# A change to a kernel

A Trainium2 kernel in raw Bass. Each change is traced through the code before it is run; then its result is given, and at the end why.

## The kernel

This version passes the check below. Parts that the changes do not touch are left out, as marked.

~~~python
import concourse.bass as bass
from concourse import mybir
from contextlib import ExitStack
F32 = mybir.dt.float32
BF16 = mybir.dt.bfloat16
I32 = mybir.dt.int32
U32 = mybir.dt.uint32
ALU = mybir.AluOpType
ACT = mybir.ActivationFunctionType
AX = mybir.AxisListType
P = 128
GRAPHS, N, D = 128, 64, 128
TOKENS = GRAPHS * N
NT = TOKENS // P
G = 4
NG = NT // G
GN = G * P
# ... lines 18 to 21 left out
NEG = -9.0e15
# ... lines 23 to 25 left out
TOPK = 2
LAYERS = 3
REGION = TOKENS + P
# ... lines 29 to 31 left out
        self.sem, self.names = sem, names.split()
    def upto(self, name, s):
        return s * len(self.names) + (self.names.index(name) + 1)
def wait(eng, steps, name, s):
    if type(s) is int and s < 0:
        return
    eng.wait_ge(steps.sem, steps.upto(name, s))
def alone(eng, c):
    eng.nop(nofuse=True)
def behind(at, n):
    return type(at.s) is not int or at.s >= n
class At:
    def __init__(self, i, j):
        self.i, self.j = i, j
        self.s = 2 * i + j if type(i) is int else (i * 2 + j if j >= 0 else i * 2 - (-j))
        self.b = j % 2
        k = j // 2
        self.half = i + k if type(i) is int or k >= 0 else i - (-k)
    def back(self, n):
        return self.s - n
def prev(at):
    return At(at.i, at.j - 1)
def tiles_of(experts):
    most = (TOKENS * TOPK - experts) // P + experts
# ... lines 56 to 58 left out
def program(nc, x, adj, gat_w, gat_wT, gat_a2, gate0_w, gate0_b, w1, b1, w2, b2,
            gnn_wT, w_ihT, w_hhT, b_ih, b_hh, gate1_w, gate1_b, w12, w3, out):
    with ExitStack() as ctx:
        def sb(name, shape, dt=F32):
            return ctx.enter_context(nc.sbuf_tensor(name, shape, dt))
# ... lines 64 to 66 left out
        c.result0 = nc.dram_tensor("result0", (TOPK * TOKENS + 2 * E0 * P, D), F32, kind="Internal").ap()
        c.result1 = nc.dram_tensor("result1", (TOPK * TOKENS + 2 * E1 * P, D), F32, kind="Internal").ap()
        c.x = sb("x_res", [P, NT, D])
        c.ident = sb("ident", [P, P])
        c.before = sb("before", [P, P], BF16)
        c.ones = sb("ones", [P, P], BF16)
        c.iota_e = sb("iota_e", [P, E1 + 1])
        c.region = sb("region", [P, E1 + 1])
        c.carry = sb("carry", [P, E1])
        c.ids = sb("ids", [P, TOPK, NT], I32)
        c.prob = sb("prob", [P, TOPK, NT])
        c.half_neg = sb("half_neg", [P, G])
        c.pad = sb("pad", [P, 2 * E1, ROW])
        c.iota_j = sb("iota_j", [P, PACK])
        c.digit = sb("digit", [P, PACK])
        c.tile_row = sb("tile_row", [1, tiles_of(E1)], I32)
        c.tile_words = sb("tile_words", [1, LEAD + words_of(E1) + PACK], I32)
        c.carry_i = sb("carry_i", [1, E1], I32)
        c.gnn_w = sb("gnn_w", [D, LAYERS * D])
        c.w_ih = sb("w_ih_sb", [D, 3 * D])
        c.w_hh = sb("w_hh_sb", [D, 3 * D])
        c.w_agg = sb("w_agg", [D, LAYERS, 3 * D])
        c.b_ih = sb("b_ih_sb", [D, 3])
        c.b_hh = sb("b_hh_sb", [D, 3])
        c.gate1_w = sb("gate1_w_sb", [D, E1])
        c.gate1_b = sb("gate1_b_sb", [P, E1])
        c.filled = ctx.enter_context(nc.semaphore("filled"))
        c.half_made = ctx.enter_context(nc.semaphore("half_made"))
        c.constants_made = ctx.enter_context(nc.semaphore("constants_made"))
        with ExitStack() as stage:
            up = stage.enter_context(nc.sbuf_tensor("w1_sb", [D, E0 * H0], F32))
            down = stage.enter_context(nc.sbuf_tensor("w2_sb", [P, E0 * H0], F32))
            up_b = stage.enter_context(nc.sbuf_tensor("b1_sb", [P, E0 * H0 // P], F32))
            down_b = stage.enter_context(nc.sbuf_tensor("b2_sb", [P, E0 * D], F32))
            weights, small_weights = ((up, w1), (down, w2)), (
                (up_b[:], b1), (down_b[:], b2.partition_broadcast(P)), (c.gnn_w[:], gnn_wT), (c.w_ih[:], w_ihT),
                (c.w_hh[:], w_hhT), (c.b_ih[:], b_ih), (c.b_hh[:], b_hh), (c.gate1_w[:], gate1_w),
                (c.gate1_b[:], gate1_b.partition_broadcast(P)))
            gat_and_routing(nc, c, x, adj, gat_w, gat_wT, gat_a2, gate0_w, gate0_b, weights, small_weights)
            experts(nc, c, 0, c.queue0, c.result0, E0, H0 // P, up, down, up_b, down_b)
        with ExitStack() as stage:
            up = stage.enter_context(nc.sbuf_tensor("w12_sb", [D, E1 * 2 * H1], F32))
            down = stage.enter_context(nc.sbuf_tensor("w3_sb", [P, E1 * H1], F32))
            gru_and_routing(nc, c, adj, ((up, w12), (down, w3)))
            experts(nc, c, 1, c.queue1, c.result1, E1, H1 // P, up, down, None, None)
        combine_out(nc, c, out)
class Shared:
    pass
def make_constants(pool, c):
    pool.memset(c.half_neg[:], -0.5).then_inc(c.half_made, 1)
    pool.memset(c.ident[:], 0.0).then_inc(c.filled, 1)
    pool.memset(c.before[:], 1.0).then_inc(c.filled, 1)
    pool.memset(c.ones[:], 1.0)
    for q in range(PACK):
        pool.memset(c.digit[:, q:q + 1], float(1 << (BITS * q)))
    pool.memset(c.tile_words[:], 0)
    pool.iota(c.iota_e[:], pattern=[[1, E1 + 1]], base=0, channel_multiplier=0,
              allow_small_or_imprecise_dtypes=True)
    pool.iota(c.region[:], pattern=[[REGION, E1 + 1]], base=0, channel_multiplier=0,
              allow_small_or_imprecise_dtypes=True)
    pool.iota(c.iota_j[:], pattern=[[1, PACK]], base=0, channel_multiplier=PACK,
              allow_small_or_imprecise_dtypes=True)
    for k in range(TOPK):
        pool.iota(c.ids[:, k, :], pattern=[[TOPK * P, NT]], base=k, channel_multiplier=TOPK)
    pool.wait_ge(c.filled, 2)
    pool.affine_select(out=c.ident[:], in_=c.ident[:], compare_op=ALU.not_equal, fill=1.0,
                       base=0, pattern=[[-1, P]], channel_multiplier=1)
    pool.affine_select(out=c.before[:], in_=c.before[:], compare_op=ALU.is_gt, fill=0.0,
                       base=0, pattern=[[1, P]], channel_multiplier=-1).then_inc(c.constants_made, 1)
    pool.memset(c.pad[:, :, 0:D], 0.0)
    pool.iota(c.pad[:, :, D:ROW].bitcast(I32), pattern=[[P, 2 * E1], [1, 1]],
              base=TOPK * TOKENS, channel_multiplier=1)
def bc(ap, n):
    return ap.unsqueeze(len(ap.shape)).to_broadcast([*ap.shape, n])
def norm_buffers(sb, name):
    m = Shared()
    m.stats = sb(name + "_stats", [P, G, 6])
    m.mv = sb(name + "_mv", [P, G, 2])
    m.vare = sb(name + "_vare", [P, G])
    m.minus_mean = sb(name + "_minus_mean", [P, G])
    m.rstd = sb(name + "_rstd", [P, G])
    m.shift = sb(name + "_shift", [P, G])
    return m
def statistics(v, c, m, V, Gs, at):
    statistics_1(v, c, m, V, at)
    statistics_2(v, c, m, V, at)
    statistics_3(v, c, m, V, Gs, at)
def statistics_1(v, c, m, V, at):
    alone(v, c)
    for t in range(G):
        last = v.bn_stats(m.stats[:, t, :], c.x[:, at.s * G + t, :])
    last.then_inc(V.sem, 1)
def statistics_2(v, c, m, V, at):
    wait(v, V, "stats", at.s)
    alone(v, c)
# ... lines 162 to 164 left out
def statistics_3(v, c, m, V, Gs, at):
    wait(v, V, "agg", at.s)
    wait(v, Gs, "shift", at.back(1))
    v.tensor_scalar(m.minus_mean[:], m.mv[:, :, 0], -1.0, None, ALU.mult)
    v.tensor_scalar(m.vare[:], m.mv[:, :, 1], EPS, None, ALU.add).then_inc(V.sem, 1)
def rstd_and_shift(pool, c, m, V, Gs, A, at):
    wait(pool, V, "vare", at.s)
    wait(pool, A, "normed", at.back(1))
    pool.tensor_tensor(m.rstd[:], m.vare[:], c.half_neg[:], ALU.pow).then_inc(Gs.sem, 1)
    wait(pool, Gs, "rstd", at.s)
    pool.tensor_tensor(m.shift[:], m.minus_mean[:], m.rstd[:], ALU.mult).then_inc(Gs.sem, 1)
def normalise(act, c, m, Gs, A, dst, at):
    wait(act, Gs, "shift", at.s)
    for t in range(G):
        last = act.activation(dst[:, t, 0:D], c.x[:, at.s * G + t, :], ACT.Identity,
# ... lines 180 to 190 left out
def route_best(v, c, r, V, at, experts_n):
    s, b = at.s, at.b
    wait(v, V, "scores", s)
    alone(v, c)
# ... lines 195 to 198 left out
    alone(v, c)
# ... lines 200 to 202 left out
def route_hot(v, c, r, V, QR, at, experts_n):
    s, b = at.s, at.b
    wait(v, V, "where", s)
    v.tensor_copy(r.wheref[:], r.where[:, :, 0:TOPK]).then_inc(V.sem, 1)
    wait(v, V, "wheref", s)
    iota = c.iota_e[:, None, 0:experts_n].to_broadcast([P, G, experts_n])
    for k in range(TOPK):
        v.tensor_tensor(r.hot[k][b][:], iota, bc(r.wheref[:, :, k], experts_n), ALU.is_equal).then_inc(V.sem, 1)
    wait(v, V, "hot1", s)
    wait(v, QR, "ranked", at.back(2))
# ... lines 213 to 216 left out
def route_ranks(v, c, r, V, Q, at, experts_n):
# ... lines 218 to 220 left out
    wait(v, V, "carried", at.back(1))
# ... lines 222 to 225 left out
    for k in range(TOPK):
        v.tensor_tensor(r.pick[k][:], r.hot[k][b][:], r.rank[:], ALU.mult).then_inc(r.picked, 1)
def route_slots(v, r, V, A, at):
    s, b = at.s, at.b
    for k in range(TOPK):
        v.wait_ge(r.picked, s * TOPK + (k + 1))
# ... lines 232 to 234 left out
    if A:
        wait(v, A, "p1", at.back(1))
    v.tensor_tensor(r.gap[:], r.top[b][:, :, 1], r.top[b][:, :, 0], ALU.subtract).then_inc(V.sem, 1)
def route_vector_3(v, c, r, V, A, at):
# ... lines 239 to 242 left out
    v.reciprocal(c.prob[:, 0, bass.ds(s * G, G)], r.den[:]).then_inc(V.sem, 1)
    wait(v, V, "p0", s)
    v.tensor_tensor(c.prob[:, 1, bass.ds(s * G, G)], r.egap[:], c.prob[:, 0, bass.ds(s * G, G)],
                    ALU.mult).then_inc(V.sem, 1)
def route_tensor(pe, c, r, V, VR, Q, at, experts_n):
    wait(pe, V, "both", at.s)
    wait(pe, VR, "carried", at.back(1))
# ... lines 250 to 255 left out
def route_buffers(sb, pb, sem, prefix, experts_n):
# ... lines 257 to 260 left out
    r.wheref = sb(prefix + "wheref", [P, G, TOPK])
    r.hot = [[sb(prefix + f"hot{k}_{b}", [P, G, experts_n]) for b in range(2)] for k in range(TOPK)]
    r.both = [sb(prefix + f"both{b}", [P, G, experts_n], BF16) for b in range(2)]
    r.rank = sb(prefix + "rank", [P, G, experts_n])
    r.pick = [sb(prefix + f"pick{k}", [P, G, experts_n]) for k in range(TOPK)]
    r.slotf = sb(prefix + "slotf", [P, TOPK, G])
    r.slots = [sb(prefix + f"slots{b}", [P, TOPK, G], U32) for b in range(2)]
# ... lines 268 to 270 left out
    r.rows = [[sb(prefix + f"rows{k}_{b}", [P, G, ROW]) for b in range(2)] for k in range(TOPK)]
# ... lines 272 to 274 left out
def queue_rows(pool, c, r, V, A, queue, at, first=0, last=TOPK * G):
    wait(pool, V, "slots", at.s)
    wait(pool, A, "rows_copied", at.s)
    alone(pool, c)
    for k, t in [divmod(m, G) for m in range(first, last)]:
        pool.indirect_dma_start(
            out=queue, out_offset=bass.IndirectOffsetOnAxis(ap=r.slots[at.b][:, k, t:t + 1], axis=0),
            in_=r.rows[k][at.b][:, t, :], in_offset=None).then_inc(r.queued[at.b], 16)
def five_deep(eng, body):
    def step(i, j):
        groups = [At(i, j - lag) for lag in range(5)]
        if type(i) is int:
            groups = [g if 0 <= g.s < NG else None for g in groups]
# ... lines 288 to 290 left out
    with eng.Fori(3, NG // 2) as i:
        step(i, 0)
        step(i, 1)
    for n in range(4):
        step(NG // 2, n)
def table_buffers(sb, sem, experts_n):
    b = Shared()
    b.held = sb("t_held", [P, experts_n])
    b.held_i = sb("t_held_i", [P, experts_n], I32)
    b.count_i = sb("t_count_i", [P, experts_n], I32)
# ... lines 301 to 303 left out
    b.base = sb("t_base", [P, experts_n + 1])
# ... lines 305 to 308 left out
    b.row_i = sb("t_row_i", [P, PACK], I32)
    b.word = sb("t_word", [P, 1])
    b.word_i = sb("t_word_i", [P, 1], I32)
# ... lines 312 to 317 left out
def tile_table(v, c, b, experts_n):
# ... lines 319 to 333 left out
    link(v.tensor_tensor_scan(b.upto[:, 1:experts_n + 1], b.unit[:], b.count[:], 0.0, ALU.mult, ALU.add))
    link(v.scalar_tensor_tensor(out=b.base[:], in0=b.upto[:], scalar=-float(P),
                                in1=c.region[:, 0:experts_n + 1], op0=ALU.mult, op1=ALU.add))
    link(v.tensor_tensor(b.passed[:], each(b.upto[:, 1:experts_n + 1], experts_n), bc(c.iota_j[:], experts_n),
                         ALU.is_le))
    link(v.tensor_reduce(b.expert[:], b.passed[:], AX.X, ALU.add))
    link(v.tensor_tensor(b.is_it[:], each(c.iota_e[:, 0:experts_n + 1], experts_n + 1),
                         bc(b.expert[:], experts_n + 1), ALU.is_equal))
    link(v.tensor_tensor(b.is_it[:], b.is_it[:], each(b.base[:], experts_n + 1), ALU.mult))
    link(v.tensor_reduce(b.row[:], b.is_it[:], AX.X, ALU.add))
    link(v.scalar_tensor_tensor(out=b.row_i[:], in0=c.iota_j[:], scalar=float(P), in1=b.row[:],
                                op0=ALU.mult, op1=ALU.add))
    link(v.tensor_scalar(b.expert[:], b.expert[:], float(experts_n - 1), None, ALU.min))
    link(v.tensor_tensor(b.expert[:], b.expert[:], c.digit[:], ALU.mult))
    link(v.tensor_reduce(b.word[:], b.expert[:], AX.X, ALU.add))
    v.tensor_copy(b.word_i[:], b.word[:]).then_inc(b.made, 1)
def write_table(eng, c, b, experts_n):
    words = words_of(experts_n)
    eng.wait_ge(b.made, 1)
    eng.dma_start(c.tile_row[0:1, 0:words * PACK].rearrange("o (w q) -> o w q", q=PACK),
                  b.row_i[0:words, :]).then_inc(b.written, 16)
    eng.dma_start(c.tile_words[0:1, LEAD:LEAD + words].rearrange("o (w q) -> o w q", q=1),
                  b.word_i[0:words, :]).then_inc(b.written, 16)
def pad_queues(eng, c, b, queue, experts_n, half):
    per = experts_n // 2
    first = experts_n * REGION + half * per * P
    eng.dma_start(queue[first:first + per * P, :].rearrange("(u p) r -> p u r", p=P),
                  c.pad[:, experts_n + half * per:experts_n + (half + 1) * per, :]).then_inc(b.padded[half], 16)
    eng.wait_ge(b.carry_made, 1)
    for e in range(half, experts_n, 2):
        at = eng.value_load(c.carry_i[0:1, e:e + 1], min_val=e * REGION, max_val=e * REGION + TOKENS)
        eng.dma_start(queue[bass.ds(at, P), :], c.pad[:, e, :]).then_inc(b.padded[half], 16)
def wait_table(sp, b, experts_n):
    for half in range(2):
        sp.wait_ge(b.padded[half], 16 * (experts_n // 2 + 1))
    sp.wait_ge(b.written, 16 * 2)
def load_share(sp, weights, s, loaded):
    for dst, src in weights:
        share = dst.shape[1] // NG
        sp.dma_start(dst[:, bass.ds(s * share, share)], src[:, bass.ds(s * share, share)]).then_inc(loaded, 16)
def gat_and_routing(nc, c, x, adj, gat_w, gat_wT, gat_a2, gate_w, gate_b, weights, small_weights):
    with ExitStack() as ctx:
        def sb(name, shape, dt=F32):
            return ctx.enter_context(nc.sbuf_tensor("a_" + name, shape, dt))
        def pb(name, shape, dt=F32):
            return ctx.enter_context(nc.psum_tensor("a_" + name, shape, dt))
        def sem(name):
            return ctx.enter_context(nc.semaphore("a_" + name))
        w_sb = sb("w", [D, D + 1])
        wT_sb = sb("wT", [D, D])
        a2_sb = sb("a2", [D, 2])
# ... lines 385 to 391 stand in the diff
        xnT = sb("xnT", [P, GN])
        h = [sb(f"h{b}", [P, G, D + 1]) for b in range(2)]
        e = sb("e", [P, G, N])
        rowmax = sb("rowmax", [P, G])
        pbd = sb("pbd", [P, G, P])
        rowsum = sb("rowsum", [P, G])
        rinv = sb("rinv", [P, G])
        pT = sb("pT", [P, GN])
        z = sb("z", [P, G, D])
        zmin = sb("zmin", [P, G, D])
        zexp = sb("zexp", [P, G, D])
        act_warm = sb("act_warm", [P, 1])
        xz = sb("xz", [P, G, D])
        rT = sb("rT", [P, GN])
        r = route_buffers(sb, pb, sem, "r_", E0)
        table = table_buffers(sb, sem, E0)
        ps_t = pb("ps_t", [P, GN])
        ps_h = pb("ps_h", [P, 2, GN])
        ps_s = pb("ps_s", [P, G * N])
        ps_p = pb("ps_p", [P, GN])
        ps_o = pb("ps_o", [P, GN])
        ps_r = pb("ps_r", [P, GN])
        ps_q = pb("ps_q", [P, GN])
        r.ps_score = ps_q[:, 0:G * E0]
# ... lines 416 to 422 stand in the diff
        AN1, AN2 = (Steps(sem(f"a_norm{k}"), "normed") for k in (1, 2))
        VM = Steps(sem("v_mask"), "neg")
        VA = Steps(sem("v_attend"), "e lrelu masked max centred sum rinv")
        VU = Steps(sem("v_update"), "z zmin xz x1")
        VS = Steps(sem("v_scores"), "ids scores top where wheref hot0 hot1 both")
        VK = Steps(sem("v_ranks"), "ranked carried slot0 slot1 slots gap")
        VP = Steps(sem("v_weights"), "den p0 p1")
        AX1, AH1 = Steps(sem("a_turned"), "xnT"), Steps(sem("a_h"), "h")
        AA, AZ = Steps(sem("a_attend"), "exp pT"), Steps(sem("a_update"), "zexp")
        AR1, AR2 = Steps(sem("a_rows"), "rT rows_copied"), Steps(sem("a_weights"), "gap_exp")
        QX, QA = Steps(sem("q_project"), "turned h s"), Steps(sem("q_attend"), "probs_turned mixed")
        QR1, QR2 = Steps(sem("q_route"), "turned scored"), Steps(sem("q_ranks"), "ranked")
# ... lines 435 to 467 stand in the diff
                sp.wait_ge(r.queued[b], 16 * TOPK * G * (NG // 2))
        @block.gpsimd
        def _(pool):
            make_constants(pool, c)
            def body(g0, g1, g2, g3, g4):
                if g4:
                    queue_rows(pool, c, r, VK, AR1, c.queue0, g4, 0, 3)
                if g0:
                    rstd_and_shift(pool, c, norm1, VN1, GN1, AN1, g0)
                if g4:
                    queue_rows(pool, c, r, VK, AR1, c.queue0, g4, 3, 5)
                if g2:
                    rstd_and_shift(pool, c, norm2, VN2, GN2, AN2, g2)
                if g4:
                    queue_rows(pool, c, r, VK, AR1, c.queue0, g4, 5, 8)
            five_deep(pool, body)
        @block.vector
        def _(v):
            v.wait_ge(c.constants_made, 1)
            v.tensor_copy(c.carry[:], c.region[:, 0:E1])
            v.memset(pbd[:], 0.0)
            def finish_weights():
                v.wait_ge(ready, 1)
                v.tensor_copy(w_sb[:, D:D + 1], ps_t[:, 0:1])
                v.tensor_copy(wa2_wide[:], ps_t[:, 1:2].to_broadcast([D, N])).then_inc(ready, 1)
            def body(g0, g1, g2, g3, g4):
                if g2:
                    xs = c.x[:, bass.ds(g2.s * G, G), :]
                    wait(v, QA, "mixed", g2.s)
                    wait(v, VA, "rinv", g2.s)
# ... lines 498 to 504 stand in the diff
                    v.tensor_scalar(zmin[:], z[:], 0.0, None, ALU.min).then_inc(VU.sem, 1)
                if g0:
                    statistics_2(v, c, norm1, VN1, g0)
                if g2:
                    v.scalar_tensor_tensor(out=xz[:], in0=z[:], scalar=0.0, in1=xs,
                                           op0=ALU.max, op1=ALU.add).then_inc(VU.sem, 1)
                if g0:
                    statistics_3(v, c, norm1, VN1, GN1, g0)
                    if type(g0.s) is int and g0.s == 0:
                        finish_weights()
                if g2:
                    wait(v, VU, "xz", g2.s)
                    wait(v, AZ, "zexp", g2.s)
                    v.scalar_tensor_tensor(out=xs, in0=zexp[:], scalar=-1.0, in1=xz[:],
                                           op0=ALU.add, op1=ALU.add).then_inc(VU.sem, 1)
                if g1:
                    wait(v, AH1, "h", g1.s)
                    wait(v, QX, "s", g1.s)
                    wait(v, AA, "exp", g1.back(1))
                    v.tensor_tensor(e[:], ps_s[:].rearrange("p (t n) -> p t n", t=G), bc(h[g1.b][:, :, D], N),
                                    ALU.add).then_inc(VA.sem, 1)
                if g2:
                    wait(v, VU, "x1", g2.s)
                    statistics_1(v, c, norm2, VN2, g2)
                if g1:
                    wait(v, VA, "e", g1.s)
                    v.scalar_tensor_tensor(out=e[:], in0=e[:], scalar=0.2, in1=e[:], op0=ALU.mult,
                                           op1=ALU.max).then_inc(VA.sem, 1)
                if g2:
                    statistics_2(v, c, norm2, VN2, g2)
                if g1:
                    wait(v, VA, "lrelu", g1.s)
                    wait(v, VM, "neg", g1.s)
                    v.tensor_tensor(e[:], e[:], neg[:], ALU.add).then_inc(VA.sem, 1)
                if g2:
                    statistics_3(v, c, norm2, VN2, GN2, g2)
                if g1:
# ... lines 542 to 548 stand in the diff
                if g3:
                    if behind(g3, 2):
                        v.wait_ge(r.queued[g3.b], 16 * TOPK * G * g3.half)
                    for k in range(TOPK):
                        last = v.tensor_copy(r.rows[k][g3.b][:, :, D:ROW].bitcast(I32),
                                             c.ids[:, k, bass.ds(g3.s * G, G)].unsqueeze(2))
                    last.then_inc(VS.sem, 1)
                    route_scores(v, r, VS, QR1, g3, E0, gb_sb[:])
                    route_best(v, c, r, VS, g3, E0)
                    route_hot(v, c, r, VS, QR2, g3, E0)
                if g1:
                    wait(v, AA, "exp", g1.s)
                    v.tensor_reduce(rowsum[:], pbd[:], AX.X, ALU.add).then_inc(VA.sem, 1)
                    wait(v, VA, "sum", g1.s)
                    v.reciprocal(rinv[:], rowsum[:]).then_inc(VA.sem, 1)
                if g4:
                    route_vector_3(v, c, r, VP, AR2, g4)
                if g3:
                    route_ranks(v, c, r, VK, QR2, g3, E0)
# ... lines 568 to 571 left out
        def _(act):
# ... lines 573 to 575 left out
            def body(g0, g1, g2, g3, g4):
# ... lines 577 to 579 left out
                if g3:
                    wait(act, QR1, "turned", g3.s)
                    act.activation(rT[:], ps_r[:], ACT.Copy).then_inc(AR1.sem, 1)
                    if behind(g3, 2):
                        act.wait_ge(r.queued[g3.b], 16 * TOPK * G * g3.half)
                    wait(act, AN2, "normed", g3.s)
                    for k in range(TOPK):
                        last = act.activation(r.rows[k][g3.b][:, :, 0:D], xn2[:], ACT.Copy)
                    last.then_inc(AR1.sem, 1)
                if g1:
                    wait(act, VA, "centred", g1.s)
                    for q in range(2):
                        rows = slice(q * N, (q + 1) * N)
                        last = act.activation(pbd[rows, :, q * N:(q + 1) * N], e[rows, :, :], ACT.Exp)
                    last.then_inc(AA.sem, 1)
                if g0:
                    wait(act, QX, "turned", g0.back(1))
                    normalise(act, c, norm1, GN1, AN1, xn, g0)
# ... lines 598 to 600 left out
                if g0:
                    wait(act, QX, "turned", g0.s)
                    act.activation(xnT[:], ps_t[:], ACT.Copy).then_inc(AX1.sem, 1)
                if g2:
                    wait(act, AR1, "rows_copied", g2.back(1))
                    normalise(act, c, norm2, GN2, AN2, xn2, g2)
                if g0:
                    wait(act, QX, "h", g0.s)
                    act.activation(h[g0.b][:].rearrange("p (b j) d -> p b (j d)", b=2), ps_h[:, :, 0:2 * (D + 1)],
# ... lines 610 to 620 left out
        def _(pe):
# ... lines 622 to 625 left out
            def body(g0, g1, g2, g3, g4):
                if g3:
                    wait(pe, AN2, "normed", g3.s)
                    wait(pe, AR1, "rT", g3.back(1))
# ... lines 630 to 633 left out
                    wait(pe, VK, "carried", g3.back(1))
# ... lines 635 to 638 left out
                if g1:
                    wait(pe, AA, "exp", g1.s)
                    wait(pe, AA, "pT", g1.back(1))
# ... lines 642 to 644 left out
                if g0:
                    wait(pe, AN1, "normed", g0.s)
                    wait(pe, AX1, "xnT", g0.back(1))
# ... lines 648 to 652 left out
                if g1:
                    wait(pe, AA, "pT", g1.s)
                    wait(pe, VU, "z", g1.back(1))
# ... lines 656 to 659 left out
                if g0:
                    wait(pe, AX1, "xnT", g0.s)
                    wait(pe, AH1, "h", g0.back(1))
# ... lines 663 to 666 left out
                if g0:
                    wait(pe, VA, "e", g0.back(1))
                    for q in range(2):
                        last = pe.matmul(ps_s[q * N:(q + 1) * N, :], wa2_wide[:],
# ... lines 671 to 675 left out
            wait(pe, AX1, "xnT", NG - 1)
            wait(pe, AA, "pT", NG - 1)
            wait(pe, VU, "z", NG - 1)
# ... lines 679 to 682 left out
def gru_and_routing(nc, c, adj, weights):
    pairs, layers = NG // 2, LAYERS
    with ExitStack() as ctx:
        def sb(name, shape, dt=F32):
            return ctx.enter_context(nc.sbuf_tensor("g_" + name, shape, dt))
        def pb(name, shape, dt=F32):
            return ctx.enter_context(nc.psum_tensor("g_" + name, shape, dt))
        def sem(name):
            return ctx.enter_context(nc.semaphore("g_" + name))
        two = range(2)
        bsum = sb("bsum", [D, 3])
        y = [sb(f"y{b}", [P, G, TOPK, D]) for b in two]
        adj_sb = [sb(f"adj{b}", [P, G, N], I32) for b in two]
# ... lines 696 to 698 left out
        state = [[sb(f"state{l}_{b}", [D, GN]) for b in two] for l in range(layers + 1)]
        tok = [sb(f"tok{b}", [P, G, D]) for b in two]
        agg = [sb(f"agg{b}", [D, GN]) for b in two]
        rg = [sb(f"rg{b}", [D, GN]) for b in two]
        zg = [sb(f"zg{b}", [D, GN]) for b in two]
        cand = [sb(f"cand{b}", [D, GN]) for b in two]
        new = [sb(f"new{b}", [D, GN]) for b in two]
        rT = sb("rT", [P, GN])
        r = route_buffers(sb, pb, sem, "q_", E1)
        table = table_buffers(sb, sem, E1)
        ps_r, ps_z = pb("ps_r", [P, GN]), pb("ps_z", [P, GN])
        ps_n = [pb(f"ps_n{b}", [P, GN]) for b in two]
        ps_hn = [pb(f"ps_hn{b}", [P, GN]) for b in two]
        ps_m = pb("ps_m", [P, GN])
        ps_q = pb("ps_q", [P, GN])
# ... lines 714 to 717 left out
        next_loaded = sem("next_weights_loaded")
        arrived = [sem(f"arrived{b}") for b in two]
# ... lines 720 to 730 left out
        QT1, QT2, QT3, QT4 = (Steps(sem(f"q_tail{k}"), n) for k, n in enumerate(("back", "turned", "scored", "ranked")))
# ... lines 732 to 734 left out
        block = ctx.enter_context(nc.Block())
        def run_steps(eng, body):
# ... lines 737 to 739 left out
            with eng.Fori(2, pairs - 1) as n:
# ... lines 741 to 745 left out
        def after(eng, s, u, back=0):
            if type(u) is int and u - back < 0:
                return
            eng.wait_ge(s, u + (1 - back))
        def after_step(eng, steps, name, u, back=0):
            if type(u) is int and u - back < 0:
                return
            eng.wait_ge(steps.sem, u * 5 + (steps.names.index(name) + 1 - 5 * back))
        def group(n, b):
            return At(n, b)
        @block.sync
        def _(sp):
            def load(at):
                if type(at.s) is not int or at.s >= 2:
                    sp.wait_ge(arrived[at.b], 32 * at.half)
                    alone(sp, c)
                    wait(sp, VH, "x2", at.back(2))
                    alone(sp, c)
                    wait(sp, VE, "edges", at.back(2))
                    alone(sp, c)
                sp.dma_start(y[at.b][:], results_of(c.result0, at.s)).then_inc(arrived[at.b], 16)
                sp.dma_start(adj_sb[at.b][:], adj[bass.ds(at.s * GN, GN), :]
                             .rearrange("(t p) d -> p t d", p=P)).then_inc(arrived[at.b], 16)
                if behind(at, 2):
                    load_share(sp, weights, at.back(2), next_loaded)
            load(At(0, 0))
            load(At(0, 1))
            with sp.Fori(1, pairs) as i:
                load(At(i, 0))
                load(At(i, 1))
            for s in (NG - 2, NG - 1):
                load_share(sp, weights, s, next_loaded)
            sp.wait_ge(next_loaded, 16 * NG * len(weights))
            pad_queues(sp, c, table, c.queue1, E1, 0)
            wait_table(sp, table, E1)
            for b in two:
                sp.wait_ge(r.queued[b], 16 * TOPK * G * pairs)
# ... lines 783 to 804 left out
        def _(pe):
# ... lines 806 to 847 left out
            def tail_turn(at):
                wait(pe, AT0, "normed", at.s)
                for t in range(G):
                    last = pe.transpose(ps_rows[at.b][:, t * P:(t + 1) * P], r.rows[0][at.b][:, t, 0:D], c.ident[:])
# ... lines 852 to 858 left out
            def body(n, has_head, has_run, has_tail):
# ... lines 860 to 863 left out
                if has_tail:
                    if has_run:
                        wait(pe, AH, "state", At(n, 1).s)
# ... lines 867 to 907 left out
        def _(act):
# ... lines 909 to 928 left out
            def tail_rows(at):
                wait(act, QT2, "turned", at.s)
                wait(act, QT3, "scored", at.back(1))
                act.activation(rT[:], ps_rows[at.b][:], ACT.Copy).then_inc(AT1.sem, 1)
                act.activation(r.rows[1][at.b][:, :, 0:D], r.rows[0][at.b][:, :, 0:D], ACT.Copy).then_inc(AT1.sem, 1)
            def tail_probs(at):
                wait(act, VK, "gap", at.s)
                act.activation(c.prob[:, 0, bass.ds(at.s * G, G)], r.gap[:], ACT.Sigmoid, scale=-1.0).then_inc(AT2.sem, 1)
                act.activation(c.prob[:, 1, bass.ds(at.s * G, G)], r.gap[:], ACT.Sigmoid).then_inc(AT2.sem, 1)
# ... lines 938 to 940 left out
            def norm_tail(at):
                if type(at.s) is not int or at.s >= 2:
                    act.wait_ge(r.queued[at.b], 16 * TOPK * G * at.half)
                normalise(act, c, tail_norm, GT, AT0, r.rows[0][at.b], at)
            def norm_head(at):
                wait(act, QH, "turned", at.back(1))
# ... lines 947 to 987 left out
        def _(v):
# ... lines 989 to 992 left out
            def gates_1(n, l, b):
                u = u_of(n, l, b)
                after(v, s_r, u)
                v.scalar_tensor_tensor(out=cand[b][:], in0=ps_hn[b][:], scalar=c.b_hh[:, 2:3], in1=rg[b][:],
                                       op0=ALU.add, op1=ALU.mult).then_inc(VR.sem, 1)
                after_step(v, VR, "reset", u)
                v.tensor_tensor(cand[b][:], ps_n[b][:], cand[b][:], ALU.add).then_inc(VR.sem, 1)
            def gates_2(n, l, b):
# ... lines 1001 to 1004 left out
                v.tensor_tensor(rg[b][:], rg[b][:], zg[b][:], ALU.mult).then_inc(VR.sem, 1)
                after_step(v, VR, "scaled", u)
                if l == layers - 1:
                    if type(n) is not int or n >= 1:
                        wait(v, QT1, "back", group(n - 1, b).s)
                v.tensor_tensor(state[l + 1][b][:], rg[b][:], new[b][:], ALU.add).then_inc(VR.sem, 1)
            def add_result(at, k):
                v.wait_ge(arrived[at.b], 32 * at.half + 32)
# ... lines 1013 to 1020 left out
            def make_edges(at):
                v.wait_ge(arrived[at.b], 32 * at.half + 32)
                for q in two:
                    rows = slice(q * N, (q + 1) * N)
                    last = v.tensor_scalar(edges[at.b][rows, :, q * N:(q + 1) * N], adj_sb[at.b][rows, :, :], 0.0,
                                           None, ALU.not_equal)
                last.then_inc(VE.sem, 1)
            def tail_1(at):
                wait(v, QT1, "back", at.s)
                xs = c.x[:, bass.ds(at.s * G, G), :]
# ... lines 1031 to 1034 left out
            def tail_ids(at):
                if type(at.s) is not int or at.s >= 2:
                    v.wait_ge(r.queued[at.b], 16 * TOPK * G * at.half)
                for k in range(TOPK):
                    last = v.tensor_copy(r.rows[k][at.b][:, :, D:ROW].bitcast(I32),
                                         c.ids[:, k, bass.ds(at.s * G, G)].unsqueeze(2))
# ... lines 1041 to 1076 left out
class Pair:
# ... lines 1078 to 1080 left out
    def done(self, back=0):
        return self.s + (1 - back) if back <= 1 else self.s - (back - 1)
    def first(self, n):
        return type(self.i) is int and self.s < n
def experts(nc, c, layer, queue, result, experts_n, chunks, up, down, up_b, down_b):
# ... lines 1086 to 1088 left out
    with ExitStack() as ctx:
        def sb(name, shape, dt=F32):
            return ctx.enter_context(nc.sbuf_tensor(f"e{layer}_" + name, shape, dt))
        def pb(name, shape, dt=F32):
            return ctx.enter_context(nc.psum_tensor(f"e{layer}_" + name, shape, dt))
        def sem(name):
            return ctx.enter_context(nc.semaphore(f"e{layer}_" + name))
# ... lines 1096 to 1105 left out
        arrived = [sem(f"arrived{k}") for k in range(held_pairs)]
# ... lines 1107 to 1110 left out
        def steps(eng, body, first_word=0, words=0):
            held = []
            def step(i, k):
                now, at_up, at_down = (Pair(i, k - lag) for lag in (0, up_lag, down_lag))
                if words and k == 0:
                    at = i * (UNROLL * PAIR // PACK) + first_word
                    held[:] = nc.values_load_multi_w_load_instructions(
                        c.tile_words[0:1, bass.ds(at, words)], engines=[eng.engine], min_val=0,
# ... lines 1119 to 1128 left out
            with eng.Fori(1, pairs // UNROLL) as i:
# ... lines 1130 to 1133 left out
        block = ctx.enter_context(nc.Block())
        @block.sync
        def _(sp):
            def load(p, rows):
                if not p.first(held_pairs):
                    sp.wait_ge(ids_copied, p.done(held_pairs))
                    alone(sp, c)
                for t in range(PAIR):
                    sp.dma_start(xq[p.k % held_pairs][:, t, :], queue[bass.ds(rows[t], P), :]
                                 ).then_inc(arrived[p.k % held_pairs], 16)
            def some(i, first, last):
                for k in range(first, last, 2):
                    at = i * (UNROLL * PAIR) + k * PAIR
                    rows = nc.values_load_multi_w_load_instructions(
                        c.tile_row[0:1, bass.ds(at, 2 * PAIR)], engines=[sp.engine], min_val=0,
                        max_val=experts_n * (REGION + P) - P,
                        skip_runtime_bounds_check_because="the table holds rows of the queue only")[1]
                    load(Pair(i, k), rows[0:PAIR])
                    load(Pair(i, k + 1), rows[PAIR:2 * PAIR])
            some(0, 0, UNROLL)
            with sp.Fori(1, pairs // UNROLL) as i:
# ... lines 1155 to 1157 left out
        def _(pool):
            def body(now, at_up, at_down, expert_of):
                if at_down:
                    pool.wait_ge(y_copied, at_down.done())
                    alone(pool, c)
                    for t in range(PAIR):
                        pool.indirect_dma_start(
                            out=result, out_offset=bass.IndirectOffsetOnAxis(ap=ids[at_down.k][:, t, :].bitcast(U32), axis=0),
# ... lines 1166 to 1170 left out
        def _(pe):
            def body(now, at_up, at_down, expert_of):
                if now:
                    b = now.k % 2
                    pe.wait_ge(arrived[now.k % held_pairs], now.i * (16 * PAIR * 2) + 16 * PAIR * (now.k // held_pairs + 1))
                    if not now.first(2):
# ... lines 1177 to 1180 left out
                if at_up:
# ... lines 1182 to 1184 left out
                    if not at_up.first(2):
# ... lines 1186 to 1194 left out
                if at_down:
# ... lines 1196 to 1200 left out
                    if not at_down.first(2):
                        pe.wait_ge(y_copied, at_down.done(2))
                    for t in range(PAIR):
                        e = expert_of(down_lag, t)
                        for q in range(chunks):
                            last = pe.matmul(ps_y[b][:, t * D:(t + 1) * D], hT[at_down.k % 4][:, t, q * P:(q + 1) * P],
                                             down[:, bass.ds(e * (chunks * P) + q * P, P)],
# ... lines 1208 to 1211 left out
        def _(act):
# ... lines 1213 to 1216 left out
            def relu_body(now, at_up, at_down, expert_of):
                if now:
                    turned_out(now)
                if at_up:
                    act.wait_ge(h_made, at_up.done())
                    if not at_up.first(4):
                        act.wait_ge(y_made, at_up.done(4))
                    e = expert_of(up_lag, 0)
                    for q in range(chunks):
                        cols = slice(q * P, (q + 1) * P)
                        last = act.activation(hT[at_up.k % 4][:, 0, cols], ps_h[at_up.k % 2][:, 0, cols], ACT.Relu,
                                              bias=up_b[:, bass.ds(e * chunks + q, 1)])
# ... lines 1229 to 1244 left out
        def _(v):
            def begin(now, expert_of):
                v.wait_ge(x_turned, now.done())
                if not now.first(UNROLL):
                    v.wait_ge(sent[now.k], now.i * (16 * PAIR))
                v.tensor_copy(ids[now.k][:], xq[now.k % held_pairs][:, :, D:ROW]).then_inc(ids_copied, 1)
                for t in range(PAIR):
                    last = v.tensor_copy(up_of[now.k % 4][:, t, :], up[:, bass.ds(expert_of(0, t) * wide, wide)])
                last.then_inc(up_copied, 1)
            def relu_body(now, at_up, at_down, expert_of):
                if now:
                    begin(now, expert_of)
                if at_up:
                    v.wait_ge(h_made, at_up.done())
                    e = expert_of(up_lag, 1)
                    for q in range(chunks):
                        cols = slice(q * P, (q + 1) * P)
                        last = v.tensor_scalar(hT[at_up.k % 4][:, 1, cols], ps_h[at_up.k % 2][:, 1, cols],
                                               up_b[:, bass.ds(e * chunks + q, 1)], 0.0, ALU.add, ALU.max)
                    last.then_inc(hT_vec, 1)
                if at_down:
                    v.wait_ge(y_made, at_down.done())
                    for t in range(PAIR):
                        e = expert_of(down_lag, t)
                        last = v.tensor_tensor(y[at_down.k][:, t, :], ps_y[at_down.k % 2][:, t * D:(t + 1) * D],
                                               down_b[:, bass.ds(e * D, D)], ALU.add)
                    last.then_inc(y_copied, 1)
            def gated_body(now, at_up, at_down, expert_of):
                if now:
                    begin(now, expert_of)
                if at_up:
                    v.wait_ge(gate_made, at_up.done())
                    v.tensor_tensor(hT[at_up.k % 4][:], ps_h[at_up.k % 2][:, :, H1:2 * H1], gate[at_up.k % 4][:],
                                    ALU.mult).then_inc(hT_vec, 1)
# ... lines 1279 to 1282 left out
def combine(v, c, y, t, k, g):
    tile = g * G + t
    return v.scalar_tensor_tensor(out=c.x[:, tile, :], in0=y[:, t, k, :],
                                  scalar=c.prob[:, k, bass.ds(tile, 1)], in1=c.x[:, tile, :],
                                  op0=ALU.mult, op1=ALU.add)
def results_of(result, s):
    return result[bass.ds(s * (TOPK * GN), TOPK * GN), :].rearrange("(t p k) d -> p t k d", p=P, k=TOPK)
def combine_out(nc, c, out):
    buffers = 4
    with ExitStack() as ctx:
        def sem(name):
            return ctx.enter_context(nc.semaphore("o_" + name))
        y = [ctx.enter_context(nc.sbuf_tensor(f"o_y{b}", [P, G, TOPK, D], F32)) for b in range(buffers)]
        arrived = [sem(f"arrived{b}") for b in range(buffers)]
        scaled, first_added, added, stored = sem("scaled"), sem("first_added"), sem("added"), sem("stored")
        block = ctx.enter_context(nc.Block())
        @block.sync
        def _(sp):
            def load(s, b):
                sp.dma_start(y[b][:], results_of(c.result1, s)).then_inc(arrived[b], 16)
            def store(s):
                sp.wait_ge(added, s + 1)
                alone(sp, c)
                sp.dma_start(out[bass.ds(s * GN, GN), :].rearrange("(t p) d -> p t d", p=P),
                             c.x[:, bass.ds(s * G, G), :]).then_inc(stored, 16)
            for s in range(buffers):
                load(s, s)
            with sp.Fori(0, NG // buffers - 1) as i:
                for b in range(buffers):
                    store(i * buffers + b)
                    load(i * buffers + (b + buffers), b)
            for s in range(NG - buffers, NG):
                store(s)
            sp.wait_ge(stored, 16 * NG)
        @block.scalar
        def _(act):
            with act.Fori(0, NG // buffers) as i:
                for b in range(buffers):
                    act.wait_ge(arrived[b], (i + 1) * 16)
                    for t in range(G):
                        last = act.activation(y[b][:, t, 1, :], y[b][:, t, 1, :], ACT.Copy,
                                              scale=c.prob[:, 1, bass.ds((i * buffers + b) * G + t, 1)])
                    last.then_inc(scaled, 1)
        @block.vector
        def _(v):
            with v.Fori(0, NG // buffers) as i:
                for b in range(buffers):
                    s = i * buffers + b
                    v.wait_ge(arrived[b], (i + 1) * 16)
# ... lines 1332 to 1336 left out
                    xs = c.x[:, bass.ds(s * G, G), :]
                    v.tensor_tensor(xs, y[b][:, :, 1, :], xs, ALU.add).then_inc(added, 1)
def lay_out(x, adj, L0_gnn_W, L0_gnn_a, L0_ffn_Wg, L0_ffn_bg, L0_ffn_W1, L0_ffn_b1, L0_ffn_W2, L0_ffn_b2,
# ... lines 1340 to 1342 left out
    a = {
        "x": x.reshape(TOKENS, D),
        "adj": adj.reshape(TOKENS, N),
# ... lines 1346 to 1365 left out
def kernel(**inputs):
# ... lines 1367 to 1373 left out
    args.append(nc.dram_tensor("out", (TOKENS, D), F32, kind="ExternalOutput").ap())
    program(nc, *args)
    r = run_bass_kernel_spmd(nc, [arrays], core_ids=[0])
    return r.results[0]["out"].reshape(GRAPHS, N, D)
~~~

## The check

Each version is built for the chip and then run in the instruction-level simulator with its race detector on. The run must end, and the outputs must be finite and agree with the reference within bounds. A version can fail by a data race, a semaphore race, a deadlock, NaN or inf, wrong values, a read of memory that it has not written, or a refusal by the build. The simulator fills memory that was never written with NaN and refuses most reads of bytes that still belong to an earlier tile.

## Change 1, to the kernel above

~~~diff
--- before.py
+++ after.py
@@ -385,7 +385,7 @@
         wa2_wide = sb("wa2_wide", [D, N])
         gw_sb = sb("gw", [D, E0])
         gb_sb = sb("gb", [P, E0])
-        adj_sb = [sb(f"adj{b}", [P, G, N], I32) for b in range(2)]
+        adj_sb = sb("adj", [P, NT, N], I32)
         neg = sb("neg", [P, G, N])
         norm1, norm2 = norm_buffers(sb, "norm1"), norm_buffers(sb, "norm2")
         xn, xn2 = sb("xn", [P, G, D]), sb("xn2", [P, G, D])
@@ -416,7 +416,7 @@
         r.ps_rank = ps_q[:, G * E0:G * E0 + (G + 1) * E0]
         loaded, next_loaded = sem("weights_loaded"), sem("next_weights_loaded")
         small_loaded, product_made = sem("small_weights_loaded"), sem("product_made")
-        arrived = [sem(f"arrived{b}") for b in range(2)]
+        arrived, here = [sem(f"arrived{s}") for s in range(NG)], sem("here")
         ready = sem("weights_ready")
         VN1, VN2 = (Steps(sem(f"v_norm{k}"), "stats agg vare") for k in (1, 2))
         GN1, GN2 = (Steps(sem(f"g_norm{k}"), "rstd shift") for k in (1, 2))
@@ -435,33 +435,26 @@
         block = ctx.enter_context(nc.Block())
         @block.sync
         def _(sp):
-            def load(at, first):
-                if not first:
-                    sp.wait_ge(arrived[at.b], 32 * at.half)
-                    alone(sp, c)
-                    wait(sp, VM, "neg", at.back(2))
-                    alone(sp, c)
-                rows = x[bass.ds(at.s * GN, GN), :]
-                sp.dma_start(c.x[:, bass.ds(at.s * G, G), :],
-                             rows.rearrange("(t p) d -> p t d", p=P)).then_inc(arrived[at.b], 16)
-                sp.dma_start(adj_sb[at.b][:], adj[bass.ds(at.s * GN, GN), :]
-                             .rearrange("(t p) d -> p t d", p=P)).then_inc(arrived[at.b], 16)
-                if behind(at, 2):
-                    load_share(sp, weights, at.back(2), next_loaded)
-            load(At(0, 0), True)
+            def load(s):
+                sp.dma_start(c.x[:, s * G:(s + 1) * G, :],
+                             x[s * GN:(s + 1) * GN, :].rearrange("(t p) d -> p t d", p=P)).then_inc(arrived[s], 16)
+                sp.dma_start(adj_sb[:, s * G:(s + 1) * G, :],
+                             adj[s * GN:(s + 1) * GN, :].rearrange("(t p) d -> p t d", p=P)).then_inc(arrived[s], 16)
+            load(0)
             for dst, src in ((w_sb[:, 0:D], gat_w), (wT_sb[:], gat_wT), (a2_sb[:], gat_a2), (gw_sb[:], gate_w),
                              (gb_sb[:], gate_b.partition_broadcast(P))):
                 sp.dma_start(dst, src).then_inc(loaded, 16)
-            load(At(0, 1), True)
+            for s in range(1, NG):
+                load(s)
             for dst, src in small_weights:
                 sp.dma_start(dst, src).then_inc(small_loaded, 16)
-            with sp.Fori(1, NG // 2) as i:
-                load(At(i, 0), False)
-                load(At(i, 1), False)
-            for s in (NG - 2, NG - 1):
-                load_share(sp, weights, s, next_loaded)
+            for dst, src in weights:
+                sp.dma_start(dst[:], src).then_inc(next_loaded, 16)
+            for s in range(NG):
+                sp.wait_ge(arrived[s], 32)
+                sp.nop(nofuse=True).then_inc(here, 1)
             sp.wait_ge(loaded, 16 * 5)
-            sp.wait_ge(next_loaded, 16 * NG * len(weights))
+            sp.wait_ge(next_loaded, 16 * len(weights))
             pad_queues(sp, c, table, c.queue0, E0, 0)
             wait_table(sp, table, E0)
             for b in range(2):
@@ -498,7 +491,7 @@
                     v.tensor_tensor(z[:], ps_o[:].rearrange("p (t d) -> p t d", t=G), bc(rinv[:], D),
                                     ALU.mult).then_inc(VU.sem, 1)
                 if g0:
-                    v.wait_ge(arrived[g0.b], 32 * g0.half + 32)
+                    v.wait_ge(here, g0.s + 1)
                     statistics_1(v, c, norm1, VN1, g0)
                 if g2:
                     wait(v, VU, "z", g2.s)
@@ -542,7 +535,7 @@
                     wait(v, VA, "masked", g1.s)
                     v.tensor_reduce(rowmax[:], e[:], AX.X, ALU.max).then_inc(VA.sem, 1)
                 if g0:
-                    v.tensor_scalar(neg[:], adj_sb[g0.b][:], 0.0, NEG, ALU.is_le, ALU.mult).then_inc(VM.sem, 1)
+                    v.tensor_scalar(neg[:], adj_sb[:, bass.ds(g0.s * G, G), :], 0.0, NEG, ALU.is_le, ALU.mult).then_inc(VM.sem, 1)
                 if g1:
                     wait(v, VA, "max", g1.s)
                     v.tensor_tensor(e[:], e[:], bc(rowmax[:], N), ALU.subtract).then_inc(VA.sem, 1)
~~~

### Trace

1. Hunks in order.
 - `adj_sb` goes from two [P, G, N] I32 buffers to one [P, NT, N] I32 buffer.
 - `arrived` goes from 2 semaphores to NG, and `here` is new.
 - The sync block loses the ring loader with its `arrived` and `VM` waits, and loses `load_share`. It gains NG unguarded loads, whole-tensor weight loads, a loop of wait, nop and `here` increments, and a new `next_loaded` target.
 - The vector wait before `statistics_1` moves from `arrived[g0.b]` to `here`.
 - The `neg` computation reads `adj_sb[:, bass.ds(g0.s * G, G), :]`.

2. Constants: TOKENS = 128·64 = 8192, NT = 8192/128 = 64, G = 4, NG = 16, GN = 512. The new `adj_sb` takes 64·64·4 = 16384 bytes per partition against 2·4·64·4 = 2048 before, a growth of 14336 bytes. Does it still fit? `x_res` takes 64·128·4 = 32768 bytes, and the [P, G, D] work buffers take 2048 bytes each. The sizes E0, H0 and E1 stand in lines left out, so the total cannot be formed. The Trainium skill's SBUF page gives about 208 KiB usable per partition on trn2. Nothing printed shows that limit being reached; this remains a residual risk only.

3. Semaphores: `arrived` grows by 14 and `here` adds 1, so 15 more. The skill's overview gives 256 per NeuronCore. The visible `Steps` and `sem` calls of this stage number a few dozen, and each stage's own are entered on its own `ExitStack`. The new names `a_arrived0` to `a_arrived15` and `a_here` do not repeat one another or a printed name in the stage. The count leaves wide room.

4. Load indices: `load(s)` writes `c.x[:, s * G:(s + 1) * G, :]` from `x[s * GN:(s + 1) * GN, :]` viewed as p t d.
 - s = 0: slots 0 to 3 and rows 0 to 511.
 - s = 7: slots 28 to 31 and rows 3584 to 4095.
 - s = 15: slots 60 to 63 and rows 7680 to 8191.

 `load(0)` plus `range(1, NG)` covers each s once. Shapes are [128, 4, 128] on both sides for x, and [128, 4, 64] for adj. In the SBUF destination the partition stays in dim 0 and t steps inside the row. All accesses are in bounds.

5. Removed waits: `wait(sp, VM, "neg", at.back(2))` kept a reused adjacency slot from being overwritten before `neg` had read it. Is a slot still reused? Each of the 16 groups has its own slots, written once, so that hazard has no second writer. The removed `sp.wait_ge(arrived[at.b], 32 * at.half)` kept two rounds from sharing one count; each `arrived[s]` now belongs to one group only. `VM` is still incremented by the `neg` instruction and still awaited by `wait(v, VM, "neg", g1.s)`.

6. Could the early x loads overwrite a result? The vector engine writes `xs` of group g2 by the x1 instruction. That follows norm1 of the same group, through statistics, h and the attention, and those statistics follow the new `here` wait. So x1 for group s comes after load s, while other loads touch disjoint slots. `make_constants` does not write `c.x` either. No unordered pair appears.

7. Arrival counting: two DMAs each add 16 to `arrived[s]`, and `sp.wait_ge(arrived[s], 32)` needs both in full. The skill's DMA page warns that intermediate values, or a semaphore shared between successive transfers, may pass a wait early. Here 32 is the total ever added to that semaphore, so neither transfer can be missing. Completion order among the 16 groups does not matter, because each wait names its own semaphore.

8. The nop: `sp.nop(nofuse=True).then_inc(here, 1)`. The skill's PSUM page warns that a nop's increment is no completion signal for earlier engine work. Does that break this use? Completion is not inferred from the nop. The wait in front of it blocks the SP sequencer until the DMAs' own completion increments have come to 32. The nop then only forwards that fact. `here` = s + 1 therefore means groups 0 to s have all landed, and only SP increments it, in sequence. The suspicion closes on `sp.wait_ge(arrived[s], 32)`.

9. Vector wait by trips: `v.wait_ge(here, g0.s + 1)`.
 - s = 0 waits for 1, s = 1 for 2.
 - In the Fori, i = 3, j = 0 gives s = 6 and waits for 7.
 - i = 7, j = 1 gives s = 15 and waits for 16, which is exactly the final value of `here`.

 After the loop g0 would have s = 16 and is dropped by `0 <= g.s < NG`. There is no off-by-one, and increments never overshoot in a way that matters, since the condition is monotone.

10. Adjacency read: `adj_sb[:, bass.ds(g0.s * G, G), :]` gives [128, 4, 64], matching `neg`. At s = 15 it covers slots 60 to 63 of 64. The start offset is a multiple of 4·64·4 = 1024 bytes, so int32 alignment holds. It is a VectorE read of SBUF, legal with a register offset in the same form as `c.x[:, bass.ds(g2.s * G, G), :]`. The adjacency bytes are covered because the same trip's `here` wait stands earlier on this engine and counts both DMAs. The first read is of written bytes.

11. Other readers of `c.x`: `normalise` on the scalar engine waits for "shift". That follows "vare", "agg" and "stats", and stats follows `here`. So those reads are ordered through the vector engine. Whether some left-out scalar or tensor line names `arrived` is not shown.

12. Weights: `sp.dma_start(dst[:], src)` moves all of `w1_sb` and `w2_sb`. The removed shares sliced both sides with equal column ranges, so source and destination have the same two-dimensional layout. Two DMAs add 32 to `next_loaded`, and the wait asks 16·len(weights) = 32. `up` and `down` are first used in `experts`, after this block. Nothing printed writes those tensors earlier. The last dim is a contiguous row, so the descriptor count stays far from the 65,535 per engine of the skill's DMA page.

13. Progress: can SP block another engine that SP needs? All input loads, gate loads, small loads and weight loads are issued before SP's first wait. The 16 arrival waits depend only on DMAs already issued. The `loaded` and `next_loaded` waits follow, also on issued DMAs. Only then come `pad_queues` and `wait_table`, which depend on the vector engine's finish, and by then `here` stands at 16. No cycle is formed.

14. Weighing: no fault was found in ordering, counting, indexing or initialisation. The riskiest new access is the vector read of `c.x` and `adj_sb` behind a relayed semaphore. It is closed by `sp.wait_ge(arrived[s], 32)` before each `here` increment, together with `v.wait_ge(here, g0.s + 1)`. What remains open is the 14336-byte growth, with a total that cannot be formed. The forecast is a pass.

Verdict before the run: it passes the check (chance of passing: 90 in 100).

### Result

The version failed with a data race.

~~~text
RaceCondition: Single-core race (core 0)
READ(pad) without proper synchronization with prior op WRITE(pad) which is Pool instruction #22, but this READ is only synchronized with Pool instructions through #4. The current op is SDMA packets on HWDGE queue of SP (qSPDynamicHW) engines 0,1,2,3,4,5,6,7,8,9,10,11,12,13,14,15 (#48 on engine 0).
Prior Instruction I-218 :  PL Memset out=[dt.float32@pad_set:[[4128, 128], [129, 32], [1, 128]]] mode=Const constant=0 
Current Instruction I-134 :  SP DMACopy wait:S[a_next_weights_loaded]>=32 out=[dt.float32@queue0_set+8586240:[[129, 128], [16512, 4], [1, 129]]] in=[dt.float32@pad_set+1032:[[4128, 128], [129, 4], [1, 129]]] queue=qSPDynamicHW mode=Copy oob_is_err=True cce_op=AluOpType.bypass single_packet=False ant_dge_precooked=True  update:S[a_t_padded0]+=16
~~~

## Trying a fix

The message says SP DMACopy I-134, waiting only for `a_next_weights_loaded` >= 32, reads `pad` without ordering after Pool Memset I-218, Pool instruction #22; SP is synchronized with Pool through #4. I-134 is the first DMA of `pad_queues`, issued before `carry_made` is awaited. `make_constants` writes `pad` after the increment of `constants_made`. The old ring loader waited on `VM` "neg"; "neg" follows `statistics_3`, which waits for Pool's earlier "shift", so SP stood behind both `pad` writes. Deleting `wait(sp, VM, "neg", at.back(2))` cut that path, and every wait left before the DMA counts only DMAs. A repair must put SP behind the memset and the following iota. `GN1` "rstd" of group 0 comes later on Pool; waiting for it leaves the shared `pad_queues` unchanged.

~~~diff
--- before.py
+++ after.py
@@ -454,4 +454,5 @@
                 sp.wait_ge(arrived[s], 32)
                 sp.nop(nofuse=True).then_inc(here, 1)
+            wait(sp, GN1, "rstd", 0)
             sp.wait_ge(loaded, 16 * 5)
             sp.wait_ge(next_loaded, 16 * len(weights))
~~~

The new wait asks for a count of 1, reached by a Pool instruction that follows both writes of `pad`. Later `GN1` increments come from Pool too, ordered after the counted one. No cycle arises: that "rstd" needs group 0's statistics and `here` >= 1, and SP has already made all 16 increments. No space is added. What remains is a second fault in the later run or in a left-out user of `arrived`. Chance of passing: 85 in 100.

The patched version passed the check.

The run confirms that ordering SP behind a later Pool instruction closes the race; it was not run on a chip. The patch cures the fault and keeps the whole change. It asks for slightly more than the `pad` writes: the first pad DMA of `c.queue0` now also depends on group 0's statistics, which "rstd" needs. The order is supplied at this call site only, not inside the shared `pad_queues`.

## Why change 1 failed

The rule, from the code and the message, is that a DMA read of what another engine wrote in the same Block needs a wait that leads back to the writer. Before the change, `load(At(7, 1))` waited for `neg` of group 13. On VectorE that follows `statistics_3`, whose `wait(v, Gs, "shift", at.back(1))` needs Pool's `shift` of group 12. In the failing version, order on a chip would rest on timing alone. The loads probably outlast the memset, so harm is possible but unclear (not run).

The trace in hindsight. Step 5 went wrong. It gave the removed `wait(sp, VM, "neg", at.back(2))` a single job, guarding a reused adjacency slot, and assumed nothing else on SP leaned on it.

Step 13 then said `pad_queues` and `wait_table` "depend on the vector engine's finish". In `pad_queues` the first `eng.dma_start` stands above `eng.wait_ge(b.carry_made, 1)`, so in the failing version that transfer depends on no VectorE work. Step 14's claim of no ordering fault falls with it.

Listing SP's remaining waits before that DMA, and looking for the writer of `c.pad` behind each, would have found the gap. Even `constants_made` would not have served, since it is raised before both pad writes. Steps 7, 8 and 9, on the arrival counts and the relay through `here`, hold.

To carry over. When a change removes a wait, list the later reads and writes that stood behind it, on that engine and on engines that wait for it, and check that each is still ordered after the earlier accesses it conflicts with; the removed wait may have carried the order for an unrelated buffer such as `c.pad`.
